# Gated delta-rule attention followed by a top-2 mixture-of-experts block

A Trainium2 kernel in raw Bass, and a series of changes to it. Each change is traced through the code, then its result is given.

Scalar, vector, tensor and GpSimd engines each run their own program through `supersteps`, which covers 128 batch-head units in 130 supersteps, taken in pairs; in one superstep stage A projects head `i`, stage B solves the triangular system of head `i - 1` over seven levels, and stage C carries the recurrent state and output of head `i - 2`. SP loads the inputs, keeps the head weights double-buffered in `par[p]`, and later stores the result. Eight PSUM banks and the SBUF buffers are reused across supersteps, and order between instructions comes from counting semaphores whose awaited values are computed from `i`, `iB` and `iC`. After the last stage B `lx` is refilled with the expert weights, and `ffn_block` runs layer norm, routing and nine experts for each of 16 batches, adding into `xall`.

## The inputs

The reference program's inputs, by name, type and shape:

~~~text
L0_attn_x: float32 [16, 512, 256]
L0_attn_Wq: float32 [1024, 256]
L0_attn_Wk: float32 [1024, 256]
L0_attn_Wv: float32 [1024, 256]
L0_attn_wq_conv: float32 [1024, 1, 4]
L0_attn_wk_conv: float32 [1024, 1, 4]
L0_attn_wv_conv: float32 [1024, 1, 4]
L0_attn_Wfa: float32 [128, 256]
L0_attn_Wfb: float32 [1024, 128]
L0_attn_Wb: float32 [8, 256]
L0_attn_Wga: float32 [128, 256]
L0_attn_Wgb: float32 [1024, 128]
L0_attn_A_log: float32 [8]
L0_attn_dt_bias: float32 [8, 128]
L0_attn_o_norm_w: float32 [128]
L0_attn_Wo: float32 [256, 1024]
L0_ffn_gate_w: float32 [8, 256]
L0_ffn_wg: float32 [8, 128, 256]
L0_ffn_wu: float32 [8, 128, 256]
L0_ffn_wd: float32 [8, 256, 128]
L0_ffn_sg: float32 [128, 256]
L0_ffn_su: float32 [128, 256]
L0_ffn_sd: float32 [256, 128]
~~~

## The kernel

This version passes the check below. Parts that the changes do not touch are left out, as marked.

~~~python
from contextlib import ExitStack
import concourse.bass as bass
from concourse import mybir
ALU = mybir.AluOpType
ACT = mybir.ActivationFunctionType
F32 = mybir.dt.float32
U32 = mybir.dt.uint32
AX_X = mybir.AxisListType.X
P = 128
BATCH, SEQ, HID = 16, 512, 256
HEADS, TAPS = 8, 4
EXPERTS = 8
KT = HID // P
NCH = SEQ // P
HALF = P // 2
LEVELS = 7
NHEAD = BATCH * HEADS
EPS_QK, EPS_NORM, EPS_LN = 1e-6, 1e-5, 1e-5
QKV = 0
FB = QKV + KT * 3 * P
GB = FB + P
CONV = GB + P
DT = CONV + 3 * TAPS
ALOG = DT + 1
PAR = ALOG + 1
TOT_AT = [None]
_at = 0
for _l in range(1, LEVELS + 1):
    TOT_AT.append(_at)
    _at += SEQ >> _l
TOT_LEN = _at
def halves(ap, h):
    return ap.rearrange("p (m two h) -> p m two h", two=2, h=h)
def after(eng, sem, value):
    if isinstance(value, int) and value <= 0:
        return
    eng.wait_ge(sem, value)
def delta_moe(nc, x, params, wfa, wga, wb, wo, onw, gate_w, ffn_w, out):
    with ExitStack() as ctx:
        def sb(name, shape, dt=F32):
            return ctx.enter_context(nc.sbuf_tensor(name, shape, dt))
        def sem(name):
            return ctx.enter_context(nc.semaphore(name))
        bank = [ctx.enter_context(nc.psum_tensor(f"bank{n}", [P, 512], F32)) for n in range(8)]
        b_q, b_k, b_v, b_lvl, b_x, b_y, b_s, b_o = bank
        xall = sb("xall", [P, BATCH * NCH * HID])
        par = [sb(f"par{p}", [P, PAR]) for p in range(2)]
        wo_sb = sb("wo_sb", [P, HEADS * HID])
        onw_sb = sb("onw_sb", [P, 1])
        wfa_sb = sb("wfa_sb", [P, KT * P])
        wga_sb = sb("wga_sb", [P, KT * P])
        wb_sb = sb("wb_sb", [P, KT * HEADS])
        gw_sb = sb("gw_sb", [P, KT * EXPERTS])
        ident4 = sb("ident4", [P, SEQ])
# ... lines 55 to 64 left out
        gaT = sb("gaT", [P, SEQ])
        bexp = sb("bexp", [P, NCH * HEADS])
        beta = sb("beta", [P, HEADS * NCH])
        y3 = [sb(f"y{n}", [P, SEQ]) for n in "qkv"]
        q = [sb(f"q{p}", [P, SEQ]) for p in range(2)]
# ... lines 70 to 80 left out
        sc = [sb(f"sc{p}", [P, NCH]) for p in range(2)]
        rinv = [sb(f"rinv{p}", [P, NCH]) for p in range(2)]
        lnk = sb("lnk", [P, NCH])
        eo = [sb(f"eo{p}", [P, NCH]) for p in range(2)]
        tot = [sb(f"tot{p}", [P, TOT_LEN]) for p in range(2)]
        kq = [sb(f"kq{p}", [P, 2 * SEQ]) for p in range(2)]
        kl = sb("kl", [P, SEQ])
        lx = sb("lx", [P, 2 * LEVELS * SEQ])
        LT = [lx[:, l * SEQ:(l + 1) * SEQ] for l in range(LEVELS)]
        XS = [lx[:, (LEVELS + l) * SEQ:(LEVELS + l + 1) * SEQ] for l in range(LEVELS)]
        T = sb("T", [P, SEQ])
        TT = [sb(f"TT{p}", [P, SEQ]) for p in range(2)]
        AT = [sb(f"AT{p}", [P, SEQ]) for p in range(2)]
        kT = [sb(f"kT{p}", [P, 3 * P]) for p in range(2)]
        vs = [sb(f"vs{p}", [P, SEQ]) for p in range(2)]
        R = sb("R", [P, P])
        W = sb("W", [P, P])
        S = [sb(f"S{p}", [P, P]) for p in range(2)]
        junk = sb("junk", [P, P])
        ss = sb("ss", [P, NCH])
        zz = sb("zz", [P, NCH])
        nrm = sb("nrm", [P, NCH])
        og = sb("og", [P, SEQ])
        ogT = sb("ogT", [P, SEQ])
        names = """pool_go dve_go sp_go x_in w_in consts ident_ok zero_ok wo_ok par_in0 par_in1 amp_ok
        bn_st bn_mv bn_var bn_rs xn_ok xnT_mm xt_ev fa_mm ga_mm be_mm fa_ev ga_ev be_ev be_one beta_ok
        q_mm k_mm v_mm f_mm g_mm tap0 dtap conv_done silu_done sq_done qk_prod
        fabs e_done f_read w_done nr_done ln_done t1_done t2_done decay_done sg_done
        sums_mm tk_done raw_done rec_done sc_done lnk_done rinv_done tot_step tot_done
        kq_ready kl_ready kcopy lvl_mm lt_done qk_ev at_init t_init tt_init t_upd tt_upd
        x_mm x_ev y_mm vt_mm vt_ev kt_mm kt_ev
        ks_mm r_done z_mm w_ev su_mm s_ready o_mm osq z_done lnz_done nrm_done og_done
        ogt_mm ogt_ev out_mm x2_add
        mask_step f_w f_st f_mv f_var f_ln f_rs f_xn f_xT_mm f_xT_ev r_mm r_max r_sub r_exp r_sum r_rec r_sc
        r_gt r_eq r_eql r_any r_rank r_cw g2_mm u2_mm silu2 h2 d_mm acc stored""".split()
        s = {n: sem(n) for n in names}
        par_in = [s["par_in0"], s["par_in1"]]
        def chunk(t, n, w=P):
            return t[:, n * w:(n + 1) * w]
        def tot_view(p, level):
            return a[p][:, :] if level == 0 else tot[p][:, TOT_AT[level]:TOT_AT[level] + (SEQ >> level)]
        block = ctx.enter_context(nc.Block())
        def supersteps(eng, batch_stage, step):
            def pair(j, bt, bc, ha, hc, A=True, B=(True, True), C=(True, True)):
                for p in range(2):
                    step(2 * j + p, j, p, bt, bc, ha + p, hc + p, A, B[p], C[p])
            batch_stage(0)
            pair(0, 0, 0, 0, 0, True, (False, True), (False, False))
            with eng.Fori(0, BATCH - 1) as b:
                with eng.Fori(1, HEADS // 2) as hp:
                    pair(b * (HEADS // 2) + hp, b, b, hp * 2, hp * 2 - 2)
                batch_stage(b + 1)
                pair(b * (HEADS // 2) + HEADS // 2, b + 1, b, 0, HEADS - 2)
            last = BATCH - 1
            with eng.Fori(1, HEADS // 2) as hp:
                pair(hp + last * (HEADS // 2), last, last, hp * 2, hp * 2 - 2)
            pair(NHEAD // 2, last, last, 0, HEADS - 2, False, (True, False), (True, True))
        @block.sync
        def _(sp):
            for src, dst in ((wfa, wfa_sb), (wga, wga_sb), (wb, wb_sb), (wo, wo_sb), (onw, onw_sb), (gate_w, gw_sb)):
                sp.dma_start(dst[:, :], src).then_inc(s["w_in"], 16)
            xt = x.rearrange("b (n p) d -> p (b n) d", p=P)
            for b in range(BATCH):
                sp.dma_start(xall[:, b * NCH * HID:(b + 1) * NCH * HID].rearrange("p (n d) -> p n d", d=HID),
                             xt[:, b * NCH:(b + 1) * NCH, :]).then_inc(s["x_in"], 16)
                if b == 0:
                    for p in range(2):
                        sp.dma_start(par[p][:, :], params[p]).then_inc(par_in[p], 16)
                sp.wait_ge(s["x_in"], 16 * (b + 1))
            def load(i, p, h):
                for done, value in (("g_mm", i - 1), ("conv_done", 3 * (i - 1)), ("f_read", i - 1), ("decay_done", i - 1)):
                    sp.wait_ge(s[done], value)
                    sp.sem_inc(s["sp_go"], 1)
                sp.dma_start(par[p][:, :], params[h]).then_inc(par_in[p], 16)
            with sp.Fori(1, HEADS // 2) as hp:
                for p in range(2):
                    load(2 * hp + p, p, 2 * hp + p)
            with sp.Fori(1, BATCH) as b:
                with sp.Fori(0, HEADS // 2) as hp:
                    for p in range(2):
                        load(b * HEADS + 2 * hp + p, p, 2 * hp + p)
            sp.wait_ge(s["x_mm"], LEVELS * NHEAD)
            sp.wait_ge(s["y_mm"], (LEVELS - 1) * NHEAD)
            sp.wait_ge(s["x_ev"], (LEVELS - 1) * NHEAD)
            sp.wait_ge(s["tt_upd"], LEVELS * NHEAD)
            sp.dma_start(lx[:, 0:(EXPERTS + 1) * 3 * HID], ffn_w).then_inc(s["f_w"], 16)
            ot = out.rearrange("b (n p) d -> p (b n) d", p=P)
            with sp.Fori(0, BATCH) as m:
                sp.wait_ge(s["acc"], (m + 1) * (EXPERTS + 1) * NCH)
                sp.sem_inc(s["sp_go"], 1)
                sp.dma_start(ot[:, bass.ds(m * NCH, NCH), :],
                             xall[:, bass.ds(m * (NCH * HID), NCH * HID)].rearrange("p (n d) -> p n d", d=HID)
                             ).then_inc(s["stored"], 16)
            sp.wait_ge(s["stored"], 16 * BATCH)
        @block.gpsimd
        def _(pool):
            pool.memset(ident4[:, :], 0.0).then_inc(s["mask_step"], 1)
            pool.wait_ge(s["mask_step"], 1)
            pool.affine_select(out=ident4[:, :].rearrange("p (n c) -> p n c", c=P),
                               in_=ident4[:, :].rearrange("p (n c) -> p n c", c=P), compare_op=ALU.not_equal,
                               fill=1.0, base=0, pattern=[[0, NCH], [-1, P]], channel_multiplier=1
                               ).then_inc(s["ident_ok"], 1)
            pool.memset(ones[:, :], 1.0).then_inc(s["consts"], 1)
            steps = 1
            for l in range(LEVELS):
                h, m = 1 << l, HALF >> l
                mv4 = mask[l][:, :].rearrange("p (n m h) -> p n m h", n=NCH, h=h)
                pool.memset(mask[l][:, :], 1.0).then_inc(s["mask_step"], 1)
                steps += 1
                pool.wait_ge(s["mask_step"], steps)
                pool.affine_select(out=mv4, in_=mv4, compare_op=ALU.is_ge, fill=0.0, base=0,
                                   pattern=[[0, NCH], [-2 * h, m], [0, h]], channel_multiplier=1
                                   ).then_inc(s["mask_step"], 1)
                steps += 1
                pool.wait_ge(s["mask_step"], steps)
                pool.affine_select(out=mv4, in_=mv4, compare_op=ALU.is_ge, fill=0.0, base=h - 1,
                                   pattern=[[0, NCH], [2 * h, m], [0, h]], channel_multiplier=-1
                                   ).then_inc(s["consts"], 1)
            pool.memset(lower[:, :], 1.0).then_inc(s["mask_step"], 1)
            pool.wait_ge(s["mask_step"], steps + 1)
            lo = lower[:, :].rearrange("p (e f) -> p e f", f=EXPERTS)
            pool.affine_select(out=lo, in_=lo, compare_op=ALU.is_gt, fill=0.0, base=0,
                               pattern=[[1, EXPERTS], [-1, EXPERTS]], channel_multiplier=0).then_inc(s["consts"], 1)
            def step(i, j, p, bt, bc, ha, hc, A, B, C):
                iB, iC, pB = i - 1, i - 2, 1 - p
                def kl_update(l):
                    h = 1 << l
                    pool.wait_ge(s["lvl_mm"], LEVELS * iB + l + 1)
                    if l == 0:
                        after(pool, s["kt_mm"], iB)
                        src = halves(k[pB][:, :], h)[:, :, 0, :]
                        pool.wait_ge(s["silu_done"], 3 * iB + 2)
                    else:
                        pool.wait_ge(s["kl_ready"], LEVELS * iB + l)
                        if l == 1:
                            pool.wait_ge(s["kcopy"], iB + 1)
                        src = halves(kl[:, :], h)[:, :, 0, :]
                    totr = tot_view(pB, l).rearrange("p (m two) -> p m two", two=2)[:, :, 1:2]
                    pool.tensor_tensor(halves(kl[:, :], h)[:, :, 0, :], src,
                                       totr.broadcast_to([P, SEQ // (2 * h), h]), ALU.mult
                                       ).then_inc(s["kl_ready"], 1)
                if B:
                    after(pool, s["x_mm"], LEVELS * iB)
                    after(pool, s["t_upd"], (LEVELS - 1) * iB)
                    pool.sem_inc(s["pool_go"], 1)
                    pool.tensor_copy(T[:, :], ident4[:, :]).then_inc(s["t_init"], 1)
                    after(pool, s["z_mm"], NCH * (iB - 1))
                    pool.sem_inc(s["pool_go"], 1)
                    pool.tensor_copy(TT[pB][:, :], ident4[:, :]).then_inc(s["tt_init"], 1)
                    pool.wait_ge(s["tot_done"], iB + 1)
                    for l in range(4):
                        kl_update(l)
                if A:
                    pool.wait_ge(s["ln_done"], i + 1)
                    pool.tensor_tensor(e_sb[:, :], e_sb[:, :], w_sb[:, :], ALU.subtract).then_inc(s["t1_done"], 1)
                    pool.wait_ge(s["t1_done"], i + 1)
                    pool.wait_ge(s["f_read"], i + 1)
                    pool.tensor_tensor(e_sb[:, :], e_sb[:, :], m_sb[:, :], ALU.subtract).then_inc(s["t2_done"], 1)
                if B:
                    kl_update(4)
                    kl_update(5)
                if A:
                    pool.wait_ge(s["decay_done"], i + 1)
                    after(pool, s["s_ready"], 3 * (i - 1))
                    for l in range(1, LEVELS + 1):
                        if l > 1:
                            pool.wait_ge(s["tot_step"], (LEVELS - 1) * i + l - 1)
                        two = tot_view(p, l - 1).rearrange("p (m two) -> p m two", two=2)
                        pool.tensor_tensor(tot_view(p, l).unsqueeze(2), two[:, :, 0:1], two[:, :, 1:2], ALU.mult
                                           ).then_inc(s["tot_step" if l < LEVELS else "tot_done"], 1)
                    pool.wait_ge(s["silu_done"], 3 * i + 3)
                    pool.tensor_tensor(y3[2][:, :], q[p][:, :], k[p][:, :], ALU.mult).then_inc(s["qk_prod"], 1)
                if B:
                    kl_update(6)
            supersteps(pool, lambda bn: None, step)
        @block.scalar
        def _(act):
            def batch_stage(bn):
                act.wait_ge(s["bn_var"], bn + 1)
                act.activation(rstd[:, :], rstd[:, :], ACT.Ln).then_inc(s["bn_rs"], 1)
                act.wait_ge(s["bn_rs"], 2 * bn + 1)
                act.activation(rstd[:, :], rstd[:, :], ACT.Exp, scale=-0.5).then_inc(s["bn_rs"], 1)
                for t in range(KT):
                    act.wait_ge(s["xnT_mm"], KT * bn + t + 1)
                    act.activation(chunk(xT, t, SEQ), bank[t][:, :], ACT.Copy).then_inc(s["xt_ev"], 1)
                act.wait_ge(s["fa_mm"], bn + 1)
                act.activation(faT[:, :], b_v[:, :], ACT.Copy).then_inc(s["fa_ev"], 1)
                act.wait_ge(s["ga_mm"], bn + 1)
                act.activation(gaT[:, :], b_q[:, :], ACT.Copy).then_inc(s["ga_ev"], 1)
                act.wait_ge(s["be_mm"], bn + 1)
                after(act, s["beta_ok"], bn)
                act.activation(bexp[:, :], b_k[:, 0:NCH * HEADS], ACT.Exp, scale=-1.0).then_inc(s["be_ev"], 1)
            def step(i, j, p, bt, bc, ha, hc, A, B, C):
                iB, iC, pB = i - 1, i - 2, 1 - p
                def tap0(t, mm):
# ... lines 276 to 280 left out
                    act.activation(y3[t][:, :], bank[t][:, :], ACT.Copy, scale=par[p][:, at:at + 1]
                                   ).then_inc(s["tap0"], 1)
                def x_evict(l):
                    h = 1 << l
                    act.wait_ge(s["x_mm"], LEVELS * iB + l + 1)
                    after(act, s["y_mm"], (LEVELS - 1) * iB - (LEVELS - 1) + l)
                    if l == 1:
                        act.wait_ge(s["zero_ok"], 1)
                    act.activation(halves(XS[l], h)[:, :, 0, :],
                                   b_x[:, 0:NCH * HALF].rearrange("p (m h) -> p m h", h=h), ACT.Copy
                                   ).then_inc(s["x_ev"], 1)
                def w_evict(n):
                    act.wait_ge(s["z_mm"], NCH * iC + n + 1)
                    act.wait_ge(s["sc_done"], iC + 1)
                    act.activation(W[:, :], b_s[:, P:2 * P], ACT.Copy, scale=sc[p][:, n:n + 1]).then_inc(s["w_ev"], 1)
# ... lines 296 to 298 left out
                    after(act, s["kt_mm"], iB)
                    act.activation(halves(kl[:, :], 1)[:, :, 1, :], halves(k[pB][:, :], 1)[:, :, 1, :], ACT.Copy
                                   ).then_inc(s["kcopy"], 1)
                if C:
                    w_evict(0)
                if A:
                    tap0(1, "k_mm")
                if C:
                    w_evict(1)
                if A:
                    tap0(2, "v_mm")
                if B:
                    x_evict(1)
                if C:
                    w_evict(2)
                if A:
                    act.wait_ge(s["f_mm"], i + 1)
                    after(act, s["t2_done"], i)
                    act.activation(e_sb[:, :], b_q[:, :], ACT.Abs, bias=par[p][:, DT:DT + 1]).then_inc(s["fabs"], 1)
                    act.wait_ge(s["fabs"], i + 1)
                    act.activation(e_sb[:, :], e_sb[:, :], ACT.Exp, scale=-1.0).then_inc(s["e_done"], 1)
                    act.activation(amp[p][:, :], par[p][:, ALOG:ALOG + 1], ACT.Exp).then_inc(s["amp_ok"], 1)
                if B:
                    x_evict(2)
                if C:
                    w_evict(3)
                if A:
                    act.wait_ge(s["nr_done"], i + 1)
                    act.activation(w_sb[:, :], w_sb[:, :], ACT.Ln).then_inc(s["ln_done"], 1)
                if B:
                    x_evict(3)
                if C:
                    act.wait_ge(s["o_mm"], NCH * (iC + 1))
                    after(act, s["z_done"], iC)
                    for n in range(NCH):
                        if n:
                            act.wait_ge(s["osq"], NCH * iC + n)
                        act.activation(junk[:, :], chunk(b_o, n), ACT.Square, accum_out=ss[:, n:n + 1]
                                       ).then_inc(s["osq"], 1)
                if B:
                    act.wait_ge(s["vt_mm"], iB + 1)
                    act.wait_ge(s["rinv_done"], iB + 1)
                    after(act, s["o_mm"], NCH * (iB - 1))
                    for n in range(NCH):
                        ins = act.activation(chunk(vs[pB], n), chunk(b_v, n), ACT.Copy, scale=rinv[pB][:, n:n + 1])
                    ins.then_inc(s["vt_ev"], 1)
                if B:
                    x_evict(4)
                if C:
                    act.wait_ge(s["z_done"], iC + 1)
                    act.activation(nrm[:, :], zz[:, :], ACT.Ln).then_inc(s["lnz_done"], 1)
                    act.wait_ge(s["lnz_done"], iC + 1)
                    act.activation(nrm[:, :], nrm[:, :], ACT.Exp, scale=-0.5).then_inc(s["nrm_done"], 1)
                if A:
                    act.wait_ge(s["t2_done"], i + 1)
                    act.wait_ge(s["amp_ok"], i + 1)
                    after(act, s["lvl_mm"], LEVELS * (i - 1))
                    after(act, s["tot_done"], i - 1)
                    act.activation(a[p][:, :], e_sb[:, :], ACT.Exp, scale=amp[p][:, 0:1]).then_inc(s["decay_done"], 1)
                if A:
                    after(act, s["vt_mm"], i - 1)
                    for t, dst in enumerate((q, k, v)):
                        act.wait_ge(s["conv_done"], 3 * i + t + 1)
                        act.activation(dst[p][:, :], y3[t][:, :], ACT.Silu).then_inc(s["silu_done"], 1)
                    for t, src in enumerate((q, k)):
                        act.wait_ge(s["silu_done"], 3 * i + t + 1)
                        act.activation(y3[t][:, :], src[p][:, :], ACT.Square).then_inc(s["sq_done"], 1)
                    act.wait_ge(s["g_mm"], i + 1)
                    after(act, s["og_done"], i - 1)
                    act.activation(sg[p][:, :], b_k[:, :], ACT.Sigmoid).then_inc(s["sg_done"], 1)
                if B:
                    x_evict(5)
                if C:
                    act.wait_ge(s["ogt_mm"], iC + 1)
                    after(act, s["out_mm"], 2 * iC)
                    act.activation(ogT[:, :], b_k[:, :], ACT.Copy).then_inc(s["ogt_ev"], 1)
                if B:
                    x_evict(6)
                    act.wait_ge(s["kt_mm"], iB + 1)
                    act.activation(kT[pB][:, :], b_x[:, 0:3 * P], ACT.Copy).then_inc(s["kt_ev"], 1)
                if A:
                    act.wait_ge(s["tk_done"], i + 1)
                    after(act, s["vt_ev"], i - 1)
                    act.activation(lnk[:, :], tk[p][:, 4:8], ACT.Ln).then_inc(s["lnk_done"], 1)
                    act.wait_ge(s["lnk_done"], i + 1)
                    act.activation(rinv[p][:, :], lnk[:, :], ACT.Exp, scale=0.5).then_inc(s["rinv_done"], 1)
            supersteps(act, batch_stage, step)
            def ffn_block(m):
                act.wait_ge(s["f_var"], m + 1)
                act.activation(rstd[:, :], rstd[:, :], ACT.Ln).then_inc(s["f_ln"], 1)
                act.wait_ge(s["f_ln"], m + 1)
                act.activation(rstd[:, :], rstd[:, :], ACT.Exp, scale=-0.5).then_inc(s["f_rs"], 1)
                for t in range(KT):
                    act.wait_ge(s["f_xT_mm"], KT * m + t + 1)
                    act.activation(chunk(xT, t, SEQ), bank[t][:, :], ACT.Copy).then_inc(s["f_xT_ev"], 1)
                act.wait_ge(s["r_sub"], m + 1)
                act.activation(bexp[:, :], bexp[:, :], ACT.Exp).then_inc(s["r_exp"], 1)
                for e in range(EXPERTS + 1):
                    n = m * (EXPERTS + 1) + e
                    act.wait_ge(s["g2_mm"], n + 1)
                    after(act, s["h2"], n - 1 if (e > 1 or isinstance(m, int)) else n - 1)
                    act.activation(q[e % 2][:, :], bank[3 + 2 * (e % 2)][:, :], ACT.Silu).then_inc(s["silu2"], 1)
            ffn_block(0)
            with act.Fori(1, BATCH) as m:
                ffn_block(m)
        @block.vector
        def _(dve):
            dve.memset(lx[:, :], 0.0).then_inc(s["zero_ok"], 1)
            dve.wait_ge(s["w_in"], 16 * 6)
            dve.tensor_scalar(wo_sb[:, :], wo_sb[:, :], onw_sb[:, 0:1], None, ALU.mult).then_inc(s["wo_ok"], 1)
            dve.wait_ge(s["consts"], 2 + LEVELS)
            dve.wait_ge(s["ident_ok"], 1)
            dve.wait_ge(s["zero_ok"], 1)
            def layernorm(m, st, mvs, var, rs, done, waits, sems):
                for n in range(NCH):
                    ins = dve.bn_stats(chunk(stats, n, 6), xall[:, bass.ds(m * (NCH * HID) + n * HID, HID)])
                ins.then_inc(s[st], 1)
                dve.wait_ge(s[st], m + 1)
                dve.sem_inc(s["dve_go"], 1)
                for n in range(NCH):
                    ins = dve.bn_aggr(chunk(mv, n, 2), chunk(stats, n, 6))
                ins.then_inc(s[mvs], 1)
                dve.wait_ge(s[mvs], m + 1)
                dve.tensor_scalar(rstd[:, :].unsqueeze(2),
                                  mv[:, :].rearrange("p (n two) -> p n two", two=2)[:, :, 1:2],
                                  EPS_LN, None, ALU.add).then_inc(s[var], 1)
                dve.wait_ge(s[rs], sems * (m + 1))
                for sem_, value in waits:
                    after(dve, s[sem_], value)
                for n in range(NCH):
                    ins = dve.tensor_scalar(chunk(xn, n, HID), xall[:, bass.ds(m * (NCH * HID) + n * HID, HID)],
                                            mv[:, 2 * n:2 * n + 1], rstd[:, n:n + 1], ALU.subtract, ALU.mult)
                ins.then_inc(s[done], 1)
            def batch_stage(bn):
                dve.wait_ge(s["x_in"], bn * 16 + 16)
                layernorm(bn, "bn_st", "bn_mv", "bn_var", "bn_rs", "xn_ok", [("xnT_mm", KT * bn)], 2)
                dve.wait_ge(s["be_ev"], bn + 1)
                dve.tensor_scalar(bexp[:, :], bexp[:, :], 1.0, None, ALU.add).then_inc(s["be_one"], 1)
                dve.wait_ge(s["be_one"], bn + 1)
                dve.reciprocal(beta[:, :].rearrange("p (h n) -> p n h", n=NCH),
                               bexp[:, :].rearrange("p (n h) -> p n h", h=HEADS)).then_inc(s["beta_ok"], 1)
            def step(i, j, p, bt, bc, ha, hc, A, B, C):
                iB, iC, pB = i - 1, i - 2, 1 - p
# ... lines 442 to 465 left out
                def qk_evict(l):
# ... lines 467 to 469 left out
                    else:
                        dve.wait_ge(s["qk_ev"], LEVELS * iB + l)
                    dve.sem_inc(s["dve_go"], 1)
                    dve.copy_predicated(halves(AT[pB][:, :], h)[:, :, 1, :],
                                        mask[l][:, :].bitcast(U32).rearrange("p (m h) -> p m h", h=h),
# ... lines 475 to 496 left out
                def conv(t):
                    dve.wait_ge(s["tap0"], 3 * i + t + 1)
                    for d in range(1, TAPS):
# ... lines 500 to 502 left out
                        ins = dve.scalar_tensor_tensor(out=y3[t][:, d:SEQ], in0=bank[t][:, 0:SEQ - d],
                                                       scalar=par[p][:, at:at + 1], in1=y3[t][:, d:SEQ],
                                                       op0=ALU.mult, op1=ALU.add)
                        ins.then_inc(s["dtap" if d < TAPS - 1 else "conv_done"], 1)
                def s_update(n):
                    dve.wait_ge(s["su_mm"], 3 * iC + n + 1)
# ... lines 509 to 518 left out
                def residual(n):
                    dve.wait_ge(s["ks_mm"], 3 * iC + n)
                    dve.wait_ge(s["vt_ev"], iC + 1)
                    dve.tensor_tensor(R[:, :], chunk(vs[p], n), b_s[:, 0:P], ALU.subtract).then_inc(s["r_done"], 1)
                for slot in range(8):
# ... lines 524 to 536 left out
                    if A and slot == 3:
                        dve.wait_ge(s["fabs"], i + 1)
                        after(dve, s["t2_done"], i)
                        dve.tensor_scalar(m_sb[:, :], b_q[:, :], par[p][:, DT:DT + 1], 0.0, ALU.add, ALU.max
                                          ).then_inc(s["f_read"], 1)
                        dve.wait_ge(s["e_done"], i + 1)
                        dve.tensor_scalar(w_sb[:, :], e_sb[:, :], 1.0, None, ALU.add).then_inc(s["w_done"], 1)
# ... lines 544 to 559 left out
                    if A and slot == 6:
                        dve.wait_ge(s["decay_done"], i + 1)
                        after(dve, s["o_mm"], NCH * (i - 1))
                        dve.wait_ge(s["silu_done"], 3 * i + 2)
# ... lines 564 to 586 left out
                    if A and slot == 7:
# ... lines 588 to 590 left out
                        ins.then_inc(s["at_init"], 1)
            supersteps(dve, batch_stage, step)
            def ffn_block(m):
                layernorm(m, "f_st", "f_mv", "f_var", "f_rs", "f_xn", [("f_xT_mm", KT * m)], 1)
                E8 = [P, NCH, EXPERTS]
                lg = b_v[:, 0:NCH * EXPERTS].rearrange("p (n e) -> p n e", e=EXPERTS)
                ex = bexp[:, :].rearrange("p (n e) -> p n e", e=EXPERTS)
                score = beta[:, :].rearrange("p (n e) -> p n e", e=EXPERTS)
                gt = e_sb[:, 0:256].rearrange("p (n e f) -> p n e f", n=NCH, e=EXPERTS)
                eq = w_sb[:, 0:256].rearrange("p (n e f) -> p n e f", n=NCH, e=EXPERTS)
                e84 = [P, NCH, EXPERTS, EXPERTS]
                dve.wait_ge(s["r_mm"], m + 1)
                dve.tensor_reduce(rec[:, :], lg, AX_X, ALU.max).then_inc(s["r_max"], 1)
                dve.wait_ge(s["r_max"], m + 1)
                dve.tensor_tensor(ex, lg, rec[:, :].unsqueeze(2).broadcast_to(E8), ALU.subtract).then_inc(s["r_sub"], 1)
                dve.wait_ge(s["r_exp"], m + 1)
                dve.tensor_reduce(zz[:, :], ex, AX_X, ALU.add).then_inc(s["r_sum"], 1)
                dve.wait_ge(s["r_sum"], m + 1)
                dve.reciprocal(ss[:, :], zz[:, :]).then_inc(s["r_rec"], 1)
                dve.wait_ge(s["r_rec"], m + 1)
                dve.tensor_tensor(score, ex, ss[:, :].unsqueeze(2).broadcast_to(E8), ALU.mult).then_inc(s["r_sc"], 1)
                dve.wait_ge(s["r_sc"], m + 1)
                other = score.unsqueeze(2).broadcast_to(e84)
                own = score.unsqueeze(3).broadcast_to(e84)
                dve.tensor_tensor(gt, other, own, ALU.is_gt).then_inc(s["r_gt"], 1)
                dve.tensor_tensor(eq, other, own, ALU.is_equal).then_inc(s["r_eq"], 1)
                dve.wait_ge(s["r_eq"], m + 1)
                lows = lower[:, :].rearrange("p (e f) -> p e f", f=EXPERTS).unsqueeze(1).broadcast_to(e84)
                dve.tensor_tensor(eq, eq, lows, ALU.mult).then_inc(s["r_eql"], 1)
                dve.wait_ge(s["r_eql"], m + 1)
                dve.wait_ge(s["r_gt"], m + 1)
                dve.tensor_tensor(gt, gt, eq, ALU.add).then_inc(s["r_any"], 1)
                dve.wait_ge(s["r_any"], m + 1)
                dve.tensor_reduce(ex, gt, AX_X, ALU.add).then_inc(s["r_rank"], 1)
                dve.wait_ge(s["r_rank"], m + 1)
                dve.scalar_tensor_tensor(out=ex, in0=ex, scalar=1.5, in1=score, op0=ALU.is_lt, op1=ALU.mult
                                         ).then_inc(s["r_cw"], 1)
                dve.wait_ge(s["r_cw"], m + 1)
                def hidden(e):
                    n = m * (EXPERTS + 1) + e
                    dve.wait_ge(s["silu2"], n + 1)
                    dve.wait_ge(s["u2_mm"], n + 1)
                    after(dve, s["d_mm"], 2 * (n - 1))
                    dve.tensor_tensor(k[e % 2][:, :], q[e % 2][:, :], bank[4 + 2 * (e % 2)][:, :], ALU.mult
                                      ).then_inc(s["h2"], 1)
                def add(e):
                    n = m * (EXPERTS + 1) + e
                    for t in range(NCH):
                        if t % 2 == 0:
                            dve.wait_ge(s["d_mm"], 2 * n + t // 2 + 1)
                        after(dve, s["acc"], NCH * n + t - NCH + 1)
                        at = bass.ds(m * (NCH * HID) + t * HID, HID)
                        dve.scalar_tensor_tensor(
                            out=xall[:, at], in0=bank[7 if t < 2 else 2][:, (t % 2) * HID:(t % 2 + 1) * HID],
                            scalar=1.0 if e == EXPERTS else bexp[:, t * EXPERTS + e:t * EXPERTS + e + 1],
                            in1=xall[:, at], op0=ALU.mult, op1=ALU.add).then_inc(s["acc"], 1)
                hidden(0)
                for e in range(EXPERTS + 1):
                    if e < EXPERTS:
                        hidden(e + 1)
                    add(e)
            dve.wait_ge(s["x2_add"], 2 * NHEAD)
            ffn_block(0)
            with dve.Fori(1, BATCH) as m:
                ffn_block(m)
        @block.tensor
        def _(pe):
            pe.wait_ge(s["ident_ok"], 1)
            pe.wait_ge(s["consts"], 1)
            pe.wait_ge(s["w_in"], 16 * 6)
            pe.wait_ge(s["zero_ok"], 1)
            pe.wait_ge(s["wo_ok"], 1)
            def turn_x(dst_sem):
                for t in range(KT):
                    for n in range(NCH):
                        ins = pe.transpose(chunk(bank[t], n), xn[:, n * HID + t * P:n * HID + (t + 1) * P], ident)
                    ins.then_inc(s[dst_sem], 1)
            def batch_stage(bn):
                pe.wait_ge(s["xn_ok"], bn + 1)
                after(pe, s["x2_add"], 2 * (HEADS * bn - 2))
                turn_x("xnT_mm")
                pe.wait_ge(s["xt_ev"], KT * (bn + 1))
                after(pe, s["raw_done"], HEADS * bn)
                for w, dst, done in ((wfa_sb, b_v, "fa_mm"), (wga_sb, b_q, "ga_mm")):
                    for t in range(KT):
                        ins = pe.matmul(dst[:, :], chunk(w, t), chunk(xT, t, SEQ), start=t == 0, stop=t == KT - 1)
                    ins.then_inc(s[done], 1)
                for n in range(NCH):
                    for t in range(KT):
                        ins = pe.matmul(b_k[:, n * HEADS:(n + 1) * HEADS], xT[:, t * SEQ + n * P:t * SEQ + (n + 1) * P],
                                        chunk(wb_sb, t, HEADS), start=t == 0, stop=t == KT - 1)
                ins.then_inc(s["be_mm"], 1)
            def step(i, j, p, bt, bc, ha, hc, A, B, C):
                iB, iC, pB = i - 1, i - 2, 1 - p
                def project(t, done):
                    for kt in range(KT):
                        at = QKV + (kt * 3 + t) * P
                        ins = pe.matmul(bank[t][:, :], par[p][:, at:at + P], chunk(xT, kt, SEQ),
                                        start=kt == 0, stop=kt == KT - 1)
                    ins.then_inc(s[done], 1)
                def level(l):
                    h = 1 << l
# ... lines 693 to 744 left out
                def k_times_s(n):
                    pe.wait_ge(s["s_ready"], 3 * iC + n)
                    pe.matmul(b_s[:, 0:P], chunk(kq[p], n), S[(n - 1) % 2][:, :], start=True, stop=True
                              ).then_inc(s["ks_mm"], 1)
# ... lines 749 to 758 left out
                for slot in range(8):
# ... lines 760 to 776 left out
                    if slot == 3 and A:
                        pe.wait_ge(s["conv_done"], 3 * i + 1)
                        pe.matmul(b_q[:, :], par[p][:, FB:FB + P], faT[:, :], start=True, stop=True
                                  ).then_inc(s["f_mm"], 1)
                    if slot == 4 and B:
                        if A:
                            pe.wait_ge(s["conv_done"], 3 * i + 3)
                        else:
                            pe.wait_ge(s["raw_done"], i)
# ... lines 786 to 789 left out
                    if slot == 5 and A:
                        pe.wait_ge(s["conv_done"], 3 * i + 2)
                        for n in range(NCH):
                            ins = pe.matmul(chunk(b_k, n), chunk(gaT, n), par[p][:, GB:GB + P], start=True, stop=True)
                        ins.then_inc(s["g_mm"], 1)
                    if slot == 6 and C:
                        if A:
# ... lines 797 to 809 left out
                    if slot == 7 and C:
                        if A:
                            pe.wait_ge(s["f_read"], i + 1)
                        pe.wait_ge(s["ogt_ev"], iC + 1)
                        for half in range(2):
# ... lines 815 to 818 left out
                    if slot == 7 and A:
                        if B:
                            pe.wait_ge(s["vt_ev"], iB + 1)
                        pe.wait_ge(s["conv_done"], 3 * i + 3)
                        pe.wait_ge(s["sq_done"], 2 * i + 2)
                        pe.wait_ge(s["qk_prod"], i + 1)
# ... lines 825 to 829 left out
                    if slot == 7 and B:
# ... lines 831 to 834 left out
                        ins.then_inc(s["kt_mm"], 1)
            supersteps(pe, batch_stage, step)
            def ffn_block(m):
                pe.wait_ge(s["f_xn"], m + 1)
                turn_x("f_xT_mm")
                pe.wait_ge(s["f_xT_ev"], KT * (m + 1))
                after(pe, s["acc"], m * (EXPERTS + 1) * NCH)
                for n in range(NCH):
                    for t in range(KT):
                        ins = pe.matmul(b_v[:, n * EXPERTS:(n + 1) * EXPERTS],
                                        xT[:, t * SEQ + n * P:t * SEQ + (n + 1) * P], chunk(gw_sb, t, EXPERTS),
                                        start=t == 0, stop=t == KT - 1)
                ins.then_inc(s["r_mm"], 1)
                def up(e):
                    n = m * (EXPERTS + 1) + e
                    for part, done, free in ((0, "g2_mm", "silu2"), (1, "u2_mm", "h2")):
                        after(pe, s[free], n - 1)
                        for t in range(KT):
                            at = e * 3 * HID + part * HID + t * P
                            ins = pe.matmul(bank[3 + part + 2 * (e % 2)][:, :], lx[:, at:at + P], chunk(xT, t, SEQ),
                                            start=t == 0, stop=t == KT - 1)
                        ins.then_inc(s[done], 1)
                def down(e):
                    n = m * (EXPERTS + 1) + e
                    pe.wait_ge(s["h2"], n + 1)
                    if e == 0:
                        pe.wait_ge(s["r_sub"], m + 1)
                    for t in range(NCH):
                        if t % 2 == 0:
                            after(pe, s["acc"], NCH * n + t - 2)
                        ins = pe.matmul(bank[7 if t < 2 else 2][:, (t % 2) * HID:(t % 2 + 1) * HID],
                                        chunk(k[e % 2], t), lx[:, (3 * e + 2) * HID:(3 * e + 3) * HID],
                                        start=True, stop=True)
                        if t % 2:
                            ins.then_inc(s["d_mm"], 1)
                up(0)
                for e in range(EXPERTS + 1):
                    if e < EXPERTS:
                        up(e + 1)
                    down(e)
            pe.wait_ge(s["f_w"], 16)
            pe.wait_ge(s["x2_add"], 2 * NHEAD)
            pe.wait_ge(s["og_done"], NHEAD)
            ffn_block(0)
            with pe.Fori(1, BATCH) as m:
                ffn_block(m)
def kernel(**inputs):
    import numpy as np
    import concourse.bacc as bacc
    from concourse.bass_utils import run_bass_kernel_spmd
    A = {n.split("_", 2)[2]: np.asarray(v) for n, v in inputs.items()}
    def down_first(w):
        return w.reshape(w.shape[0], -1, P).transpose(2, 1, 0)
    qkv = np.stack([down_first(A[n]).reshape(P, KT, HEADS, P) for n in ("Wq", "Wk", "Wv")], 2)
    par = np.concatenate([
        qkv.transpose(3, 0, 1, 2, 4).reshape(HEADS, P, KT * 3 * P),
        A["Wfb"].reshape(HEADS, P, P).transpose(0, 2, 1),
        A["Wgb"].reshape(HEADS, P, P).transpose(0, 2, 1),
        *(A[n].reshape(HEADS, P, TAPS) for n in ("wq_conv", "wk_conv", "wv_conv")),
        A["dt_bias"].reshape(HEADS, P, 1),
        np.broadcast_to(A["A_log"].reshape(HEADS, 1, 1), (HEADS, P, 1))], 2)
    gates = np.concatenate([A["wg"], A["sg"][None]], 0)
    ups = np.concatenate([A["wu"], A["su"][None]], 0)
# ... lines 898 to 902 left out
    arrays = {
# ... lines 904 to 906 left out
        "wga_dram": down_first(A["Wga"]).reshape(P, KT * P),
        "wb_dram": down_first(A["Wb"]).reshape(P, KT * HEADS),
        "wo_dram": A["Wo"].reshape(HID, HEADS, P).transpose(2, 1, 0).reshape(P, HEADS * HID),
        "onw_dram": A["o_norm_w"].reshape(P, 1),
        "gate_w_dram": down_first(A["gate_w"]).reshape(P, KT * EXPERTS),
# ... lines 912 to 915 left out
    args = [nc.dram_tensor(n, v.shape, mybir.dt.from_np(v.dtype), kind="ExternalInput").ap()
            for n, v in arrays.items()]
    out = nc.dram_tensor("out_dram", (BATCH, SEQ, HID), F32, kind="ExternalOutput").ap()
# ... lines 919 to 922 left out
~~~

## The check

Each version is built for the chip and then run in the instruction-level simulator with its race detector on. The run must end, and the outputs must be finite and agree with the reference within bounds. A version can fail by a data race (a PSUM bank conflict among them), a semaphore race, a deadlock, NaN or inf, wrong values, a read of memory that it has not written, or a refusal by the build. The simulator fills memory that was never written with NaN and refuses most reads of bytes that still belong to an earlier tile.

## Change 1, to the kernel above

~~~diff
--- before.py
+++ after.py
@@ -148,9 +148,11 @@
                         sp.dma_start(par[p][:, :], params[p]).then_inc(par_in[p], 16)
                 sp.wait_ge(s["x_in"], 16 * (b + 1))
             def load(i, p, h):
-                for done, value in (("g_mm", i - 1), ("conv_done", 3 * (i - 1)), ("f_read", i - 1), ("decay_done", i - 1)):
-                    sp.wait_ge(s[done], value)
-                    sp.sem_inc(s["sp_go"], 1)
+                sp.wait_ge(s["g_mm"], i - 1)
+                sp.wait_ge(s["conv_done"], 3 * (i - 1))
+                sp.wait_ge(s["f_read"], i - 1)
+                sp.wait_ge(s["decay_done"], i - 1)
+                sp.wait_ge(s["w_in"], 16 * 6)
                 sp.dma_start(par[p][:, :], params[h]).then_inc(par_in[p], 16)
             with sp.Fori(1, HEADS // 2) as hp:
                 for p in range(2):
~~~

In `load`, the change drops the `sp_go` increment after each of the four waits, writes those waits one after another, and adds a wait on `w_in` before the DMA. Two things are to be checked: whether four loop-valued waits may stand in a row with no `sem_inc` between them, and whether the DMA into `par[p]` starts only after every earlier reader of that buffer.

`load` now runs five waits in program order before `sp.dma_start(par[p][:, :], params[h])`. The Trainium skill, page "DMA: Bandwidth & Descriptors", states that a DMA's semaphore wait happens on the issuing sequencer before dispatch, so all five come first. The scalar program already has such a row: `t2_done`, `amp_ok`, `lvl_mm` and `tot_done`, all valued from `i`, precede one activation with no increment between them. No printed line waits on `sp_go`. `w_in` reaches 16 * 6 from six loads that SP issued first.

For superstep `i`, `par[p]` last served superstep `i - 2`. Its QKV columns feed `bank[t]`, which `tap0` and `conv` read with their own `par[p]` scalars; three `conv_done` counts close these. `f_read` follows `fabs`, which follows `f_mm`, closing FB and DT. `g_mm` sits on the last GB matmul, and matmuls complete in program order. `decay_done` follows `amp_ok`, closing ALOG. The values `i - 1` and `3 * (i - 1)` include all of superstep `i - 2`, so the overwrite comes behind every reader.

Verdict: it passes the check.

Result: the version passed the check.

## Change 2, to the kernel above

~~~diff
--- before.py
+++ after.py
@@ -124,16 +124,17 @@
             def pair(j, bt, bc, ha, hc, A=True, B=(True, True), C=(True, True)):
                 for p in range(2):
                     step(2 * j + p, j, p, bt, bc, ha + p, hc + p, A, B[p], C[p])
+            last = BATCH - 1
             batch_stage(0)
             pair(0, 0, 0, 0, 0, True, (False, True), (False, False))
-            with eng.Fori(0, BATCH - 1) as b:
+            pair(1, 0, 0, 2, 0)
+            with eng.Fori(2, HEADS // 2) as hp:
+                pair(hp, 0, 0, hp * 2, hp * 2 - 2)
+            with eng.Fori(1, BATCH) as b:
+                batch_stage(b)
+                pair(b * (HEADS // 2), b, b - 1, 0, HEADS - 2)
                 with eng.Fori(1, HEADS // 2) as hp:
                     pair(b * (HEADS // 2) + hp, b, b, hp * 2, hp * 2 - 2)
-                batch_stage(b + 1)
-                pair(b * (HEADS // 2) + HEADS // 2, b + 1, b, 0, HEADS - 2)
-            last = BATCH - 1
-            with eng.Fori(1, HEADS // 2) as hp:
-                pair(hp + last * (HEADS // 2), last, last, hp * 2, hp * 2 - 2)
             pair(NHEAD // 2, last, last, 0, HEADS - 2, False, (True, False), (True, True))
         @block.sync
         def _(sp):
@@ -167,7 +168,7 @@
             ot = out.rearrange("b (n p) d -> p (b n) d", p=P)
             with sp.Fori(0, BATCH) as m:
                 sp.wait_ge(s["acc"], (m + 1) * (EXPERTS + 1) * NCH)
-                sp.sem_inc(s["sp_go"], 1)
+                sp.wait_ge(s["f_w"], 16)
                 sp.dma_start(ot[:, bass.ds(m * NCH, NCH), :],
                              xall[:, bass.ds(m * (NCH * HID), NCH * HID)].rearrange("p (n d) -> p n d", d=HID)
                              ).then_inc(s["stored"], 16)
~~~

The change regroups the loops in `supersteps`, writing `pair(1, 0, 0, 2, 0)` outside any loop, and replaces the `sp_go` increment before the output store with a wait on `f_w`. Two things are to be checked: whether every superstep is emitted once, in order, with the same step, batch and head indices, and whether the store still follows the `acc` count and `f_w` reaches 16.

Pair numbers now come as 0, then 1 written out, then 2 and 3 from `eng.Fori(2, HEADS // 2)`, then `4b` to `4b + 3` for each `b` from 1 to 15, then 64: each once and ascending. `pair(1, 0, 0, 2, 0)` carries what `hp = 1`, `b = 0` gave. The boundary pair keeps batches `b` and `b - 1` with heads 0 and 6, and still follows `batch_stage(b)`. With a literal `i`, `after` drops only waits for 0 or less, which any semaphore meets. All four compute engines share `supersteps`, so increments and awaited counts stay matched, and SP's own load loops are untouched.

Each batch adds 9 experts times 4 chunks, 36, to `acc`, and SP still waits for `(m + 1) * (EXPERTS + 1) * NCH` before the store. `f_w` receives 16 from the one `ffn_w` DMA, issued earlier in SP's program. PE waits for `f_w` at 16 before `ffn_block(0)`, so `acc` rises only once that count is full, and the new wait holds nothing back. No printed line waits on the `sp_go` count that is dropped.

Verdict: it passes the check.

Result: the version passed the check.

## Change 3, on top of change 2

~~~diff
--- before.py
+++ after.py
@@ -5,6 +5,7 @@
 ACT = mybir.ActivationFunctionType
 F32 = mybir.dt.float32
 U32 = mybir.dt.uint32
+LN_EXP = "natural_log_exp_and_others"
 AX_X = mybir.AxisListType.X
 P = 128
 BATCH, SEQ, HID = 16, 512, 256
@@ -168,7 +169,7 @@
             ot = out.rearrange("b (n p) d -> p (b n) d", p=P)
             with sp.Fori(0, BATCH) as m:
                 sp.wait_ge(s["acc"], (m + 1) * (EXPERTS + 1) * NCH)
-                sp.wait_ge(s["f_w"], 16)
+                sp.sem_inc(s["sp_go"], 1)
                 sp.dma_start(ot[:, bass.ds(m * NCH, NCH), :],
                              xall[:, bass.ds(m * (NCH * HID), NCH * HID)].rearrange("p (n d) -> p n d", d=HID)
                              ).then_inc(s["stored"], 16)
@@ -367,6 +368,7 @@
                     act.wait_ge(s["g_mm"], i + 1)
                     after(act, s["og_done"], i - 1)
                     act.activation(sg[p][:, :], b_k[:, :], ACT.Sigmoid).then_inc(s["sg_done"], 1)
+                    act.preload_act_table_set(LN_EXP)
                 if B:
                     x_evict(5)
                 if C:
@@ -385,6 +387,7 @@
                     act.activation(rinv[p][:, :], lnk[:, :], ACT.Exp, scale=0.5).then_inc(s["rinv_done"], 1)
             supersteps(act, batch_stage, step)
             def ffn_block(m):
+                act.preload_act_table_set(LN_EXP)
                 act.wait_ge(s["f_var"], m + 1)
                 act.activation(rstd[:, :], rstd[:, :], ACT.Ln).then_inc(s["f_ln"], 1)
                 act.wait_ge(s["f_ln"], m + 1)
~~~

The change adds `preload_act_table_set(LN_EXP)` after the `Sigmoid` activation and at the head of the scalar `ffn_block`, and replaces the store's `f_w` wait with an `sp_go` increment. Two things are to be checked: whether every activation after a preload, across `Fori` back edges too, runs with a set holding its function, and whether each output store still waits for its block's `acc` count.

The first preload stands behind `Sigmoid` on the scalar queue, which is strict FIFO, so it cannot change the table ahead of that activation. The Trainium skill, page "ScalarE: Activation LUTs", puts exp and ln together in `natural_log_exp_and_others`, puts copy and abs in every set, and states that a back-end pass places a load before every activation that needs one. The Copy, Abs, Ln and Exp activations that follow are thus served, and `Silu`, `Sigmoid` or any other function outside the set gets its own load. That pass works per block, so a `Fori` body entered from its back edge is covered as well. In `ffn_block`, nine `Silu` activations may leave another set active, and the head preload precedes the next `Ln`.

SP waits for `acc` at `36 * (m + 1)`, raises `sp_go`, then issues the store; the wait precedes the DMA in its program. `add` raises `acc` once per chunk written, 36 per batch. PE itself waits for `f_w` before `ffn_block(0)`. Neither preload carries a `then_inc`, so neither moves a semaphore count.

Verdict: it passes the check.

Result: the version passed the check.

## Change 4, on top of change 3

~~~diff
--- before.py
+++ after.py
@@ -368,7 +368,6 @@
                     act.wait_ge(s["g_mm"], i + 1)
                     after(act, s["og_done"], i - 1)
                     act.activation(sg[p][:, :], b_k[:, :], ACT.Sigmoid).then_inc(s["sg_done"], 1)
-                    act.preload_act_table_set(LN_EXP)
                 if B:
                     x_evict(5)
                 if C:
@@ -387,7 +386,6 @@
                     act.activation(rinv[p][:, :], lnk[:, :], ACT.Exp, scale=0.5).then_inc(s["rinv_done"], 1)
             supersteps(act, batch_stage, step)
             def ffn_block(m):
-                act.preload_act_table_set(LN_EXP)
                 act.wait_ge(s["f_var"], m + 1)
                 act.activation(rstd[:, :], rstd[:, :], ACT.Ln).then_inc(s["f_ln"], 1)
                 act.wait_ge(s["f_ln"], m + 1)
~~~

The change deletes both calls of `preload_act_table_set(LN_EXP)` from the scalar engine's program and leaves the constant `LN_EXP` defined. Two things are to be checked: whether each `Ln` and `Exp` activation still has a table set holding its function loaded before it, loop entries included, and whether every semaphore count and wait around the `Sigmoid` and `f_var` steps stands without those calls.

The scalar program uses `Ln`, `Exp`, `Copy`, `Abs`, `Square`, `Silu` and `Sigmoid`, and the deleted calls were the only explicit table loads printed. The Trainium skill, page "ScalarE: Activation LUTs", states that a pass of the compiler back end puts a load before every activation that needs one. So the `Ln` into `lnk` after `Sigmoid`, and the `Ln` on `rstd` after the nine `Silu` activations of the preceding batch, each find a set with their function. The pass works per block, so the bodies of `Fori` loops get their loads whichever edge enters them. `LN_EXP` is then a string that no call reads.

Neither deleted call carried a `then_inc` or stood for a wait. `Sigmoid` still waits for `g_mm` at `i + 1` and `og_done` at `i - 1` and raises `sg_done` once; `x_evict(5)` behind it still waits for `x_mm` at `7 * iB + 6`. In `ffn_block`, `Ln` waits for `f_var` at `m + 1` and raises `f_ln`, and `Exp` waits for `f_ln` before it overwrites `rstd`. Every count equals that of the version it starts from.

Verdict: it passes the check.

Result: the version passed the check.

## Change 5, on top of change 2

~~~diff
--- before.py
+++ after.py
@@ -168,7 +168,7 @@
             ot = out.rearrange("b (n p) d -> p (b n) d", p=P)
             with sp.Fori(0, BATCH) as m:
                 sp.wait_ge(s["acc"], (m + 1) * (EXPERTS + 1) * NCH)
-                sp.wait_ge(s["f_w"], 16)
+                sp.sem_inc(s["sp_go"], 1)
                 sp.dma_start(ot[:, bass.ds(m * NCH, NCH), :],
                              xall[:, bass.ds(m * (NCH * HID), NCH * HID)].rearrange("p (n d) -> p n d", d=HID)
                              ).then_inc(s["stored"], 16)
@@ -343,8 +343,6 @@
                     for n in range(NCH):
                         ins = act.activation(chunk(vs[pB], n), chunk(b_v, n), ACT.Copy, scale=rinv[pB][:, n:n + 1])
                     ins.then_inc(s["vt_ev"], 1)
-                if B:
-                    x_evict(4)
                 if C:
                     act.wait_ge(s["z_done"], iC + 1)
                     act.activation(nrm[:, :], zz[:, :], ACT.Ln).then_inc(s["lnz_done"], 1)
~~~

The change replaces the `f_w` wait before the output store with an `sp_go` increment and deletes the call of `x_evict(4)` after the `vs` evictions. Two things are to be checked: whether `x_ev` rises by `LEVELS - 1` in each superstep with B, as its waiters count, and whether each `XS[l]` that a later matmul reads receives that superstep's product from `b_x`.

In the printed code only `x_evict` raises `x_ev`, once per call. The calls left are levels 1, 2, 3, 5 and 6: five per superstep with B, against `LEVELS - 1` = 6. The waits are unchanged. SP asks for `(LEVELS - 1) * NHEAD` = 768 before it loads `ffn_w`, and 5 * 128 = 640 is all that ACT can supply.

Every product that `x_evict` copies is read from the same `b_x[:, 0:NCH * HALF]`, so PE may write level 5 only after level 4 is evicted, and `XS[4]` holds its product only then. The signal for both is `x_ev` at `6 * iB + 4`.

In the first superstep with B, `iB = 0`, ACT leaves `x_evict(3)` with `x_ev` at 3. Its next `x_evict` call, `x_evict(5)`, waits for `x_mm >= 6`. Level 4 was the fifth product, and PE is held short of the sixth until `x_ev` is 4. Only `x_evict(5)` could add that one, and it waits for the sixth product. PE and ACT wait for each other, and the store's `acc` wait, kept ahead of `sp_go`, is never met.

Verdict: it deadlocks.

Result: the version deadlocked.

~~~text
DeadlockException: Deadlock detected!
simulate(): machine quiescent with 12 timeline(s) still parked — deadlock:
  Core 0: PE waits for ACT, ACT waits for PE.
  The program has branches, so an instruction said to be still to come may never run.
  Core 0: PE is stuck at I-5957 (EventSemaphore, just before kernel.py:724): x_ev (Sem169) is 3 and must be >= 4. ACT I-1182 (Activation, kernel.py:290) would add 1, but ACT is stuck at it; 46 more instructions would add to it.
  Core 0: ACT is stuck at I-1182 (Activation, kernel.py:290): x_mm (Sem168) is 5 and must be >= 6. PE I-5979 (Matmult, kernel.py:715) would add 1, but comes 18 instructions after I-5957, where PE is stuck; 64 more instructions would add to it.
[cut]
~~~
